# A change to a kernel

A Trainium2 kernel in Tile for eight cores. Each change is traced through the code before it is run; then its result is given, and at the end why.

## The inputs

From the reference program:

~~~python
kernel_name = 'mk_seq_preln_d1_jaxref_r4_07a966'
~~~

The reference program's inputs, by name, type and shape, before any split over the cores:

~~~text
L0_attn_x: bfloat16 [4, 512, 512]
L0_attn_Wq: bfloat16 [512, 512]
L0_attn_bq: bfloat16 [512]
L0_attn_Bq: bfloat16 [16, 512]
L0_attn_Aq: bfloat16 [512, 16]
L0_attn_Wk: bfloat16 [512, 512]
L0_attn_bk: bfloat16 [512]
L0_attn_Bk: bfloat16 [16, 512]
L0_attn_Ak: bfloat16 [512, 16]
L0_attn_Wv: bfloat16 [512, 512]
L0_attn_bv: bfloat16 [512]
L0_attn_Bv: bfloat16 [16, 512]
L0_attn_Av: bfloat16 [512, 16]
L0_attn_Wo: bfloat16 [512, 512]
L0_attn_bo: bfloat16 [512]
L0_attn_Bo: bfloat16 [16, 512]
L0_attn_Ao: bfloat16 [512, 16]
L0_ffn_w_gate: bfloat16 [512, 2048]
L0_ffn_w_up: bfloat16 [512, 2048]
L0_ffn_w_down: bfloat16 [2048, 512]
~~~

## The kernel

This version passes the check below.

~~~python
from concourse import mybir
import concourse.bass as bass
from concourse.libnrt import PhysicalAddress, get_dma_mask_from_physical
from concourse.replica_groups import logical_to_physical_core_id
from concourse.masks import make_identity
BF = mybir.dt.bfloat16
F32 = mybir.dt.float32
ALU = mybir.AluOpType
ACTF = mybir.ActivationFunctionType
AX = mybir.AxisListType
Pool = mybir.EngineType.Pool
def input_shard_spec():
    s = {"L0_attn_x": (("core_a", "core_b"), None, None)}
    for n in "qkv":
        s["L0_attn_W" + n] = ("hbm", None)
        s["L0_attn_A" + n] = ("hbm", None)
        s["L0_attn_b" + n] = ("hbm",)
    return s
def _peer(arm, r):
    base = arm.logical - arm.logical % 8
    phys = logical_to_physical_core_id(base + r, arm.node_id_4)
    pa = PhysicalAddress.from_phys(phys, node_id=arm.node_id_4)
    return pa, get_dma_mask_from_physical(arm.pa.phys, phys)
def kernel(tc, ins, outs):
    nc = tc.nc
    out = outs[0]
    g = lambda n: ins["L0_attn_" + n]
    PE, DVE, ACT, GP, SP = nc.tensor, nc.vector, nc.scalar, nc.gpsimd, nc.sync
    SCALE = 32 ** -0.5
    U32 = mybir.dt.uint32
    U16 = mybir.dt.uint16
    with tc.sbuf_pool(name="c", bufs=1) as cp, tc.sbuf_pool(name="w", bufs=2) as wp, tc.psum_pool(name="ps", bufs=1) as pp:
        T = lambda shape, name, dt=BF: cp.tile(shape, dt, name=name)
        psA = lambda shape, name, dt=F32: pp.tile(shape, dt, name=name, tag="A", bufs=2)
        psS = lambda shape, name, dt=F32: pp.tile(shape, dt, name=name, tag="S", bufs=3)
        psV = lambda shape, name, dt=F32: pp.tile(shape, dt, name=name, tag="V", bufs=1)
        wn = T([128, 3, 2, 512], "wn")
        xnat = T([128, 4, 512], "xnat")
        bnat = T([96, 512], "bnat")
        bon = T([16, 512], "bon")
        boT = T([128, 4, 16], "boT")
        anat = T([128, 3, 2, 16], "anat")
        bcol = T([128, 3, 2, 1], "bcol")
        won = T([128, 4, 512], "won")
        aon = T([128, 4, 16], "aon")
        aoT = T([33, 512], "aoT")
        rcv = T([128, 2, 256], "rcv")
        every = T([128, 8, 2, 512], "every")
        ident = T([128, 128], "ident")
        ones = T([128, 512], "ones")
        neg1 = T([128, 128], "neg1")
        ax = T([128, 3, 2, 128], "ax")
        stt = T([128, 4, 32], "stt")
        toT = T([33, 256], "toT")
        mcs = [T([128, 128], "mc%d" % i) for i in range(3)]
        zero = lambda eng, ap: eng.memset(ap.bitcast(U32), 0)
        DVE.memset(ones[:], 1.0)
        zero(DVE, bnat[:])
        make_identity(nc, ident[:])
        GP.memset(neg1[:], -1.0)
        half = T([128, 4, 2], "half", F32)
        GP.memset(half[:, :, 0:1], -0.5)
        GP.memset(half[:, :, 1:2], 0.5)
        epst = T([128, 1], "epst", F32)
        GP.memset(epst[:], 1e-5)
        zero(GP, ax[:])
        zero(GP, stt[:])
        for m in mcs:
            zero(GP, m[:])
        zero(GP, rcv[:])
        zero(GP, every[:])
        zero(GP, aoT[0:32, :])
        zero(GP, toT[0:32, :])
        GP.memset(toT[32:33, :], 1.0)
        pid = SP.partition_id()
        h = pid % 2
        ACT.dma_start(out=wn[:, 0], in_=g("Wq")[:, :].rearrange("(t p) d -> p t d", p=128))
        xr = g("x")[0]
        SP.dma_start(out=xnat[:, 0:2], in_=xr[bass.ds((1 - h) * 256, 256), :].rearrange("(t p) d -> p t d", p=128))
        SP.dma_start(out=xnat[:, 2:4], in_=xr[bass.ds(h * 256, 256), :].rearrange("(t p) d -> p t d", p=128))
        for i, n in enumerate("qkv"):
            SP.dma_start(out=bnat[(0, 16, 64)[i]:(0, 16, 64)[i] + 16, :], in_=g("B" + n)[:, :])
        SP.dma_start(out=wn[:, 1], in_=g("Wk")[:, :].rearrange("(t p) d -> p t d", p=128))
        for i, n in enumerate("qkv"):
            SP.dma_start(out=anat[:, i], in_=g("A" + n)[:, :].rearrange("(t p) r -> p t r", p=128))
        SP.dma_start(out=wn[:, 2], in_=g("Wv")[:, :].rearrange("(t p) d -> p t d", p=128))
        for i, n in enumerate("qkv"):
            SP.dma_start(out=bcol[:, i], in_=g("b" + n)[:].rearrange("(t p o) -> p t o", p=128, o=1))
        SP.dma_start(out=bon[:, 0:256], in_=g("Bo")[:, bass.ds(h * 256, 256)])
        SP.dma_start(out=bon[:, 256:512], in_=g("Bo")[:, bass.ds((1 - h) * 256, 256)])
        wov = g("Wo")
        SP.dma_start(out=won[:, :, 0:256], in_=wov[:, bass.ds(h * 256, 256)].rearrange("(t p) d -> p t d", p=128))
        SP.dma_start(out=won[:, :, 256:512], in_=wov[:, bass.ds((1 - h) * 256, 256)].rearrange("(t p) d -> p t d", p=128))
        SP.dma_start(out=aon[:], in_=g("Ao")[:, :].rearrange("(t p) r -> p t r", p=128))
        SP.dma_start(out=aoT[32:33, :], in_=g("bo")[:].rearrange("(o d) -> o d", o=1))
        wg = T([128, 4, 2048], "wg")
        wu = T([128, 4, 2048], "wu")
        wd = T([128, 4, 4, 512], "wd")
        wgv = ins["L0_ffn_w_gate"][:, :].rearrange("(t p) i -> p t i", p=128)
        wuv = ins["L0_ffn_w_up"][:, :].rearrange("(t p) i -> p t i", p=128)
        wdv = ins["L0_ffn_w_down"][:, :].rearrange("(b p a) d -> p b a d", p=128, a=4)
        for c in range(2):
            SP.dma_start(out=wg[:, :, c * 1024:(c + 1) * 1024], in_=wgv[:, :, c * 1024:(c + 1) * 1024])
            SP.dma_start(out=wu[:, :, c * 1024:(c + 1) * 1024], in_=wuv[:, :, c * 1024:(c + 1) * 1024])
            SP.dma_start(out=wd[:, 2 * c:2 * c + 2], in_=wdv[:, 2 * c:2 * c + 2])
        ACT.preload_act_table_set("natural_log_exp_and_others")
        with tc.collective(replica_groups=[list(range(8))], shared_outs=[every[:], rcv[:]], sems=3) as cc, tc.manual_schedule(engines={mybir.EngineType.PE, mybir.EngineType.Activation, mybir.EngineType.DVE}):
            p = psV([128, 512], "warm")
            for i in range(6):
                PE.matmul(p[:], ones[:, 0:128], ones[:], start=True, stop=True)
            wT = T([128, 4, 768], "wT")
            def wtr(i, eng):
                p = psS([128, 4, 256], "wtp", BF)
                for ot in range(2):
                    for dt in range(4):
                        PE.transpose(p[:, dt, ot * 128:ot * 128 + 128], wn[:, i, ot, dt * 128:dt * 128 + 128], ident[:])
                eng(wT[:, :, i * 256:(i + 1) * 256], p[:])
            xT = T([128, 4, 512], "xT")
            st6 = T([128, 4, 6], "st6", F32)
            mv = T([128, 4, 2], "mv", F32)
            wtr(0, ACT.copy)
            def xtr(c):
                xp = psA([128, 4, 256], "xtp", BF)
                for t in (2 * c, 2 * c + 1):
                    for dt in range(4):
                        PE.transpose(xp[:, dt, (t % 2) * 128:(t % 2) * 128 + 128], xnat[:, t, dt * 128:dt * 128 + 128], ident[:])
                    DVE.bn_stats(st6[:, t], xnat[:, t])
                for t in (2 * c, 2 * c + 1):
                    DVE.bn_aggr(mv[:, t], st6[:, t])
                ACT.copy(xT[:, :, c * 256:c * 256 + 256], xp[:])
            xtr(0)
            bT = T([128, 4, 96], "bT")
            p = psV([128, 4, 96], "btp", BF)
            for dt in range(4):
                PE.transpose(p[:, dt], bnat[:, dt * 128:dt * 128 + 128], ident[0:96, 0:96])
            ACT.copy(bT[:], p[:])
            xtr(1)
            wtr(1, DVE.tensor_copy)
            rs = T([128, 4, 2], "rs", F32)
            lnv = T([128, 4, 1], "lnv", F32)
            rhl = T([128, 4, 2], "rhl")
            ACT.activation(lnv[:], mv[:, :, 1:2], ACTF.Ln, bias=epst[:])
            rstd, std = rs[:, :, 0:1], rs[:, :, 1:2]
            ACT.activation(rstd, lnv[:], ACTF.Exp, scale=-0.5)
            ACT.activation(std, lnv[:], ACTF.Exp, scale=0.5)
            wtr(2, ACT.copy)
            DVE.tensor_copy(stt[:, :, 0:2], mv[:, :, 0:1].to_broadcast([128, 4, 2]))
            DVE.tensor_tensor(stt[:, :, 2:4], mv[:, :, 0:1].to_broadcast([128, 4, 2]), stt[:, :, 0:2], ALU.subtract)
            DVE.tensor_copy(rhl[:, :, 0:1], rstd)
            DVE.tensor_tensor(rhl[:, :, 1:2], rstd, rhl[:, :, 0:1], ALU.subtract)
            DVE.tensor_copy(stt[:, :, 4:5], std)
            DVE.tensor_tensor(stt[:, :, 5:6], std, stt[:, :, 4:5], ALU.subtract)
            lt = T([128, 512], "lt")
            lp = psA([128, 512], "ltp")
            qT = T([128, 2, 512], "qT")
            kT = T([128, 2, 512], "kT")
            v = T([128, 4, 256], "v")
            axT = T([128, 768], "axT")
            pj = {}
            def pmain(hg, i, ps):
                p = pj[hg, i] = ps([128, 512], "qkp")
                c0 = i * 256 + hg * 128
                def mm(dt):
                    PE.matmul(p[:], wT[:, dt, c0:c0 + 128], xT[:, dt], start=(dt == 0), stop=False)
                return [lambda dt=dt: mm(dt) for dt in range(4)]
            def pfin(hg, i):
                p = pj[hg, i]
                c0 = i * 256 + hg * 128
                PE.matmul(p[:], axT[:, c0:c0 + 128], lt[:], start=False, stop=True)
                DVE.tensor_tensor((qT, kT)[i][:, hg], p[:], rbc[:], ALU.mult)
            def vproj(t):
                p = psV([128, 256], "vp")
                for dt in range(4):
                    PE.matmul(p[:], xT[:, dt, t * 128:t * 128 + 128], wT[:, dt, 512:768], start=(dt == 0), stop=False)
                PE.matmul(p[:], lt[:, t * 128:t * 128 + 128], axT[:, 512:768], start=False, stop=True)
                ACT.activation(v[:, t], p[:], ACTF.Copy, scale=rs[:, t, 0:1])
            bw = psV([128, 112], "bw")
            def wsums(p, c, i):
                for ot in range(2):
                    for dt in range(4):
                        c0 = i * 256 + ot * 128
                        PE.matmul(p[:, c + ot:c + ot + 1], wT[:, dt, c0:c0 + 128], ones[:, 0:1], start=(dt == 0), stop=(dt == 3))
            wsums(bw, 96, 0)
            for dt in range(4):
                PE.matmul(bw[:, 0:96], ones[:, 0:128], bT[:, dt], start=(dt == 0), stop=(dt == 3))
            for dt in range(2):
                PE.matmul(lp[0:96, :], bT[:, dt], xT[:, dt], start=(dt == 0), stop=False)
            wsums(bw, 98, 1)
            for dt in range(2, 4):
                PE.matmul(lp[0:96, :], bT[:, dt], xT[:, dt], start=False, stop=(dt == 3))
            wsums(bw, 100, 2)
            for t in range(4):
                PE.matmul(lp[96:128, t * 128:t * 128 + 128], stt[:, t], ident[:], start=True, stop=True, tile_position=(0, 96))
            ACT.copy(lt[:], lp[:])
            p = psS([128, 512], "rbp")
            for t in range(4):
                for e in range(2):
                    PE.matmul(p[:, t * 128:t * 128 + 128], rhl[:, t, e:e + 1].to_broadcast([128, 128]), ident[:], start=(e == 0), stop=(e == 1))
            rbc = T([128, 512], "rbc", F32)
            ACT.copy(rbc[:], p[:])
            for f in pmain(0, 0, psS):
                f()
            ab = T([128, 3, 2, 16], "ab", F32)
            abs_ = T([128, 3, 2], "abs_", F32)
            wsn = T([128, 3, 2, 1], "wsn", F32)
            DVE.tensor_tensor(ab[:, 0:2], anat[:, 0:2], bw[:, 0:32].rearrange("p (w o r) -> p w o r", w=2, o=1).to_broadcast([128, 2, 2, 16]), ALU.mult)
            DVE.tensor_tensor(ab[:, 2:3], anat[:, 2:3], bw[:, 64:80].rearrange("p (w o r) -> p w o r", w=1, o=1).to_broadcast([128, 1, 2, 16]), ALU.mult)
            DVE.tensor_reduce(abs_[:], ab[:], AX.X, ALU.add)
            for w, r in ((0, 0), (1, 16), (0, 32), (1, 48), (2, 64)):
                GP.tensor_scalar(ax[:, w, :, r:r + 16], anat[:, w], 0.5, 0.0, ALU.mult, ALU.add)
            GP.tensor_copy(ax[:, :, :, 100:102], bcol[:].to_broadcast([128, 3, 2, 2]))
            def axstep(n, w0, w1, wsp):
                w = slice(w0, w1)
                if n == 0:
                    DVE.scalar_tensor_tensor(wsn[:, w, :, 0], abs_[:, w], -0.5, wsp.rearrange("p (w o) -> p w o", o=2), ALU.mult, ALU.subtract)
                elif n == 1:
                    DVE.tensor_copy(ax[:, w, :, 96:97], wsn[:, w])
                elif n == 2:
                    DVE.tensor_tensor(ax[:, w, :, 97:98], wsn[:, w], ax[:, w, :, 96:97], ALU.subtract)
                elif n == 3:
                    DVE.tensor_copy(ax[:, w, :, 98:100], ax[:, w, :, 96:98])
                else:
                    p = psV([128, (w1 - w0) * 256], "axp", BF)
                    for i in range(w0, w1):
                        for ot in range(2):
                            c0 = (i - w0) * 256 + ot * 128
                            PE.transpose(p[:, c0:c0 + 128], ax[:, i, ot], ident[:])
                    ACT.copy(axT[:, w0 * 256:w1 * 256], p[:])
            for n in range(5):
                axstep(n, 0, 3, bw[:, 96:102])
            DVE.tensor_tensor(lt[32:64, :], lp[0:32, :], lt[0:32, :], ALU.subtract)
            for f in pmain(0, 1, psS):
                f()
            pfin(0, 0)
            pfin(0, 1)
            snd = T([128, 2, 256], "snd")
            own = T([128, 2, 256], "own")
            UN = [(0, 0), (1, 0), (0, 1), (1, 1), (2, 0), (2, 1), (3, 0), (3, 1)]
            st = {}
            def S(u, j):
                qt, hg = UN[u]
                s = psS([128, 512], "s")
                r = slice(32 * j, 32 * j + 32)
                PE.matmul(s[:], qT[r, hg, qt * 128:qt * 128 + 128], kT[r, hg, :], start=True, stop=True)
                DVE.tensor_reduce(mcs[u % 3][:, 32 * j:32 * j + 1], s[:], AX.X, ALU.max)
            def mx(u, nf):
                mf = psS([128, 512], "mf")
                for i in range(nf):
                    PE.matmul(mf[:, 128:512], ones[:, 0:128], ones[:, 0:384], start=True, stop=True)
                mp = mf[:, 0:64].bitcast(BF)
                PE.transpose(mp, mcs[u % 3][:], ident[:])
                st[u, "m"] = wp.tile([128, 1, 128], BF, name="mT", bufs=3)
                ACT.copy(st[u, "m"][:, 0], mp)
            def fill(n):
                mf = psS([128, 512], "mf")
                for i in range(n):
                    PE.matmul(mf[:, 128:512], ones[:, 0:128], ones[:, 0:384], start=True, stop=True)
            def ST(u, pr, extra):
                qt, hg = UN[u]
                a = psA([128, 2, 4, 128], "a")
                m = st[u, "m"]
                for e in range(2):
                    j = 2 * pr + e
                    PE.matmul(a[:, e], neg1[32 * j:32 * j + 1, :], m[32 * j:32 * j + 1].to_broadcast([1, 4, 128]), start=True, stop=False, skip_group_check=True)
                for f in extra:
                    f()
                for kt in range(4):
                    for e in range(2):
                        j = 2 * pr + e
                        r = slice(32 * j, 32 * j + 32)
                        PE.matmul(a[:, e, kt], kT[r, hg, kt * 128:kt * 128 + 128], qT[r, hg, qt * 128:qt * 128 + 128], start=False, stop=(kt == 3), skip_group_check=True)
                P = wp.tile([128, 2, 4, 128], BF, name="P", bufs=4)
                st[u, pr] = P
                ACT.activation(P[:], a[:], ACTF.Exp, scale=SCALE)
            def PV(u):
                qt, hg = UN[u]
                ov = psV([128, 2, 128], "ov")
                for kt in range(4):
                    for j in range(4):
                        r = slice(32 * j, 32 * j + 32)
                        c0 = hg * 128 + 32 * j
                        PE.matmul(ov[r, 0], v[:, kt, c0:c0 + 32], st[u, j // 2][:, j % 2, kt], start=(kt == 0), stop=(kt == 3), tile_position=(0, 32 * j), skip_group_check=True)
                    for j in range(4):
                        r = slice(32 * j, 32 * j + 32)
                        PE.matmul(ov[r, 1], ones[:, 0:32], st[u, j // 2][:, j % 2, kt], start=False, stop=(kt == 3), tile_position=(0, 32 * j), skip_group_check=True)
                ls = wp.tile([128, 128], F32, name="ls")
                rc = wp.tile([128, 128], F32, name="rc")
                ACT.activation(ls[:], ov[:, 1], ACTF.Ln)
                ACT.activation(rc[:], ls[:], ACTF.Exp, scale=-1.0)
                st[u, "o"] = ov, rc
            def PVmul(u):
                qt, hg = UN[u]
                ov, rc = st[u, "o"]
                dst = (snd, own)[qt // 2]
                DVE.tensor_tensor(dst[:, hg, (qt % 2) * 128:(qt % 2) * 128 + 128], ov[:, 0], rc[:], ALU.mult)
            woT = T([128, 4, 512], "woT")
            def wotr(c):
                p = psS([128, 2, 512], "wop", BF)
                for dd in range(2):
                    for ot in range(4):
                        dt = 2 * c + dd
                        PE.transpose(p[:, dd, ot * 128:ot * 128 + 128], won[:, ot, dt * 128:dt * 128 + 128], ident[:])
                ACT.copy(woT[:, 2 * c:2 * c + 2], p[:])
            def aotr():
                p = psS([16, 512], "aop", BF)
                for ot in range(4):
                    PE.transpose(p[:, ot * 128:ot * 128 + 128], aon[:, ot], ident[:])
                ACT.activation(aoT[0:16, :], p[:], ACTF.Copy, scale=0.5)
                p = psS([128, 4, 16], "bop", BF)
                for dt in range(4):
                    PE.transpose(p[:, dt], bon[:, dt * 128:dt * 128 + 128], ident[0:16, 0:16])
                ACT.copy(boT[:], p[:])
            src = lambda dt: own[:, dt] if dt < 2 else rcv[:, dt - 2]
            x1 = T([128, 2, 512], "x1", F32)
            xn2 = T([128, 2, 512], "xn2")
            x2T = T([128, 4, 256], "x2T")
            s2 = T([128, 2, 6], "s2", F32)
            mv2 = T([128, 2, 2], "mv2", F32)
            r2 = T([128, 2, 1], "r2", F32)
            def oproj(t):
                tk = slice(t * 128, t * 128 + 128)
                p = psV([16, 128], "top")
                for dt in range(4):
                    PE.matmul(p[:], boT[:, dt], src(dt)[:, tk], start=(dt == 0), stop=(dt == 3))
                ACT.copy(toT[0:16, tk], p[:])
                p = psS([128, 512], "op")
                for dt in range(4):
                    PE.matmul(p[:], src(dt)[:, tk], woT[:, dt], start=(dt == 0), stop=False)
                PE.matmul(p[:], toT[:, tk], aoT[:], start=False, stop=True)
                DVE.tensor_tensor(x1[:, t], p[:], xnat[:, 2 + t], ALU.add)
                DVE.bn_stats(s2[:, t], x1[:, t])
                DVE.bn_aggr(mv2[:, t], s2[:, t])
                GP.tensor_scalar(r2[:, t], mv2[:, t, 1:2], 1e-5, 0.0, ALU.add, ALU.add)
                GP.tensor_tensor(r2[:, t], r2[:, t], half[:, 0, 0:1], ALU.pow)
            def ln2(t):
                DVE.tensor_scalar(xn2[:, t], x1[:, t], mv2[:, t, 0:1], r2[:, t], ALU.subtract, ALU.mult)
            def x2tr(t):
                tk = slice(t * 128, t * 128 + 128)
                p = psV([128, 4, 128], "x2p", BF)
                for dt in range(4):
                    PE.transpose(p[:, dt], xn2[:, t, dt * 128:dt * 128 + 128], ident[:])
                (ACT.copy if t else DVE.tensor_copy)(x2T[:, :, tk], p[:])
            hs = T([128, 2, 4, 4, 128], "hs")
            pdl = {}
            def gu(t, b):
                tk = slice(t * 128, t * 128 + 128)
                pd = psA([128, 2, 4, 128], "pd")
                for i, w in enumerate((wg, wu)):
                    for a in range(4):
                        for dt in range(4):
                            PE.matmul(pd[:, i, a], w[:, dt, b * 512 + a:b * 512 + 512:4], x2T[:, dt, tk], start=(dt == 0), stop=(dt == 3))
                pdl[t, b] = pd
            def gv(t, b):
                pd = pdl[t, b]
                W = lambda n, k: wp.tile([128, k, 128], BF, name=n)
                sg, hh, ha, mk, hi, lo, th = W("sg", 4), W("hh", 4), W("ha", 4), W("mk", 4), W("hi", 2), W("lo", 2), W("th", 2)
                ACT.activation(sg[:], pd[:, 0], ACTF.Silu)
                DVE.tensor_tensor(hh[:], sg[:], pd[:, 1], ALU.mult)
                DVE.tensor_scalar(ha[:].bitcast(U16), hh[:].bitcast(U16), 0x7FFF, None, ALU.bitwise_and)
                pend.append((t, b, hh, ha, mk, hi, lo, th))
            pend = []
            def sel():
                if not pend:
                    return
                t, b, hh, ha, mk, hi, lo, th = pend.pop(0)
                DVE.tensor_tensor(hi[:], ha[:, 0:2], ha[:, 2:4], ALU.max)
                DVE.tensor_tensor(lo[:], ha[:, 0:2], ha[:, 2:4], ALU.min)
                DVE.tensor_tensor(th[:, 0], hi[:, 0], hi[:, 1], ALU.min)
                DVE.tensor_tensor(th[:, 1], lo[:, 0], lo[:, 1], ALU.max)
                DVE.tensor_tensor(th[:, 0], th[:, 0], th[:, 1], ALU.max)
                DVE.tensor_tensor(mk[:], ha[:], th[:, 0:1].to_broadcast([128, 4, 128]), ALU.is_ge)
                DVE.tensor_tensor(hs[:, t, b], hh[:], mk[:], ALU.mult)
            mine = T([128, 2, 512], "mine")
            ov_ = out[:, :, :].rearrange("b l d -> (b l) d").rearrange("(r t p) d -> p r t d", r=8, p=128)
            def down(t, b):
                if b == 0:
                    st["d", t] = psS([128, 512], "dp")
                p = st["d", t]
                for a in range(4):
                    PE.matmul(p[:], hs[:, t, b, a], wd[:, b, a], start=(b == 0 and a == 0), stop=(b == 3 and a == 3))
                if b < 3:
                    return
                DVE.tensor_tensor(mine[:, t], p[:], x1[:, t], ALU.add)
                for arm in tc.SwitchCoreId([Pool]):
                    r = arm.logical % 8
                    if r:
                        pa, mask = _peer(arm, 0)
                        cc.remote_dma(every[:, r, t], mine[:, t], remote_sem=cc.sems[1 + t], pid=pa.pnc, routing_id=pa.rid, dma_engine_mask=mask)
                    else:
                        tot = 0
                        for q in range(1, 8):
                            phys = logical_to_physical_core_id(arm.logical - arm.logical % 8 + q, arm.node_id_4)
                            tot += get_dma_mask_from_physical(phys, arm.pa.phys).bit_count()
                        cc.wait_inc(cc.sems[1 + t], tot, acquire=[every[:, :, t]])
                SP.dma_start(out=ov_[:, 0, t], in_=mine[:, t])
                SP.dma_start(out=ov_[:, 1:4, t], in_=every[:, 1:4, t])
                (ACT if t else SP).dma_start(out=ov_[:, 4:8, t], in_=every[:, 4:8, t])
            f = pmain(1, 0, psA)
            for x in f:
                x()
            S(0, 0)
            S(0, 1)
            wotr(0)
            S(0, 2)
            pfin(1, 0)
            f = pmain(1, 1, psA)
            f[0]()
            f[1]()
            S(0, 3)
            f[2]()
            f[3]()
            S(1, 2)
            mx(0, 0)
            S(1, 3)
            pfin(1, 1)
            fill(4)
            ST(0, 0, [])
            vproj(0)
            fill(2)
            S(1, 0)
            vproj(1)
            S(1, 1)
            fill(2)
            ST(0, 1, [lambda: S(2, 2)])
            vproj(2)
            fill(2)
            S(2, 3)
            vproj(3)
            mx(1, 6)
            S(2, 0)
            wotr(1)
            S(2, 1)
            for u in range(1, 8):
                n = u < 6
                if u == 7:
                    oproj(0)
                ST(u, 0, ([lambda: S(u + 2, 2)] if n else []) + ([lambda: PVmul(u - 2)] if 1 < u < 7 else []) + ([lambda: S(u + 2, 3)] if n else []))
                if u < 7:
                    mx(u + 1, 5 if u < 3 else 3)
                else:
                    fill(2)
                ST(u, 1, [lambda j=j: S(u + 2, j) for j in (0, 1)] if n else [])
                PV(u - 1)
                if u == 4:
                    aotr()
                if u == 5:
                    for arm in tc.SwitchCoreId([Pool]):
                        r = arm.logical % 8
                        pa, mask = _peer(arm, r ^ 1)
                        cc.remote_dma(rcv[:], snd[:], remote_sem=cc.sems[0], pid=pa.pnc, routing_id=pa.rid, dma_engine_mask=mask)
                        cc.wait_inc(cc.sems[0], mask.bit_count(), acquire=[rcv[:]])
                if u >= 6:
                    PVmul(u - 1)
                if u == 7:
                    ln2(0)
            fill(2)
            x2tr(0)
            PV(7)
            ACT.preload_act_table_set("silu_and_others")
            PVmul(7)
            gu(0, 0)
            oproj(1)
            gu(0, 1)
            gv(0, 0)
            ln2(1)
            gu(0, 2)
            gv(0, 1)
            sel()
            gu(0, 3)
            x2tr(1)
            gv(0, 2)
            sel()
            down(0, 0)
            gu(1, 0)
            gv(0, 3)
            sel()
            down(0, 1)
            gu(1, 1)
            gv(1, 0)
            sel()
            sel()
            down(0, 2)
            gu(1, 2)
            gv(1, 1)
            sel()
            down(0, 3)
            gv(1, 2)
            sel()
            gu(1, 3)
            gv(1, 3)
            sel()
            for b in range(4):
                down(1, b)
~~~

## The check

Each version is built for the chip and then run in the instruction-level simulator with its race detector on. The run must end, and the outputs must be finite and agree with the reference within bounds. A version can fail by a data race, a semaphore race, a deadlock, NaN or inf, wrong values, a read of memory that it has not written, or a refusal by the build. The simulator fills memory that was never written with NaN and refuses most reads of bytes that still belong to an earlier tile. Tile gives a tile its slot at its first write; tiles of one tag take their slots in the order in which the code first writes them, while other ready work may be reordered; a deadlock over slots is found when the kernel is built. The race detector takes semaphore waits and drains, with what follows from them, as order. Queue order serves between TensorE's matmuls and transposes, except in the row-tile case below; on another engine it does not order a compute instruction's write after an earlier compute instruction's read, whatever the distance. It also counts as data races, when nothing orders them, two engines on one PSUM bank and 32-partition quadrant, reads included; two matmuls from different row tiles of one tiling mode into one bank and quadrant; and two Pool instructions in which different Q7 cores both read or both write the same 16 partitions, the cores being counted from each operand's start partition. A wait on an engine's compute instruction covers its earlier compute instructions. Most reads of SBUF or PSUM bytes last written under another tensor's name are refused, padding included.

## Change 1, to the kernel above

~~~diff
--- before.py
+++ after.py
@@ -317,6 +317,7 @@
             s2 = T([128, 2, 6], "s2", F32)
             mv2 = T([128, 2, 2], "mv2", F32)
             r2 = T([128, 2, 1], "r2", F32)
+            l2 = T([128, 1], "l2", F32)
             def oproj(t):
                 tk = slice(t * 128, t * 128 + 128)
                 p = psV([16, 128], "top")
@@ -330,9 +331,13 @@
                 DVE.tensor_tensor(x1[:, t], p[:], xnat[:, 2 + t], ALU.add)
                 DVE.bn_stats(s2[:, t], x1[:, t])
                 DVE.bn_aggr(mv2[:, t], s2[:, t])
-                GP.tensor_scalar(r2[:, t], mv2[:, t, 1:2], 1e-5, 0.0, ALU.add, ALU.add)
-                GP.tensor_tensor(r2[:, t], r2[:, t], half[:, 0, 0:1], ALU.pow)
+                if t:
+                    GP.tensor_scalar(r2[:, t], mv2[:, t, 1:2], 1e-5, 0.0, ALU.add, ALU.add)
+                    GP.tensor_tensor(r2[:, t], r2[:, t], half[:, 0, 0:1], ALU.pow)
             def ln2(t):
+                if not t:
+                    ACT.activation(l2[:], mv2[:, t, 1:2], ACTF.Ln, bias=epst[:])
+                    ACT.activation(r2[:, t], l2[:], ACTF.Exp, scale=-0.5)
                 DVE.tensor_scalar(xn2[:, t], x1[:, t], mv2[:, t, 0:1], r2[:, t], ALU.subtract, ALU.mult)
             def x2tr(t):
                 tk = slice(t * 128, t * 128 + 128)
@@ -432,15 +437,19 @@
             S(2, 1)
             for u in range(1, 8):
                 n = u < 6
-                if u == 7:
-                    oproj(0)
                 ST(u, 0, ([lambda: S(u + 2, 2)] if n else []) + ([lambda: PVmul(u - 2)] if 1 < u < 7 else []) + ([lambda: S(u + 2, 3)] if n else []))
                 if u < 7:
                     mx(u + 1, 5 if u < 3 else 3)
-                else:
-                    fill(2)
+                if u == 6:
+                    PV(5)
+                    PVmul(5)
+                if u == 7:
+                    oproj(0)
                 ST(u, 1, [lambda j=j: S(u + 2, j) for j in (0, 1)] if n else [])
-                PV(u - 1)
+                if u == 7:
+                    ln2(0)
+                if u != 6:
+                    PV(u - 1)
                 if u == 4:
                     aotr()
                 if u == 5:
@@ -449,43 +458,39 @@
                         pa, mask = _peer(arm, r ^ 1)
                         cc.remote_dma(rcv[:], snd[:], remote_sem=cc.sems[0], pid=pa.pnc, routing_id=pa.rid, dma_engine_mask=mask)
                         cc.wait_inc(cc.sems[0], mask.bit_count(), acquire=[rcv[:]])
-                if u >= 6:
-                    PVmul(u - 1)
-                if u == 7:
-                    ln2(0)
-            fill(2)
-            x2tr(0)
+            PVmul(6)
             PV(7)
             ACT.preload_act_table_set("silu_and_others")
+            x2tr(0)
             PVmul(7)
             gu(0, 0)
+            gv(0, 0)
+            sel()
             oproj(1)
             gu(0, 1)
-            gv(0, 0)
+            gv(0, 1)
             ln2(1)
+            sel()
             gu(0, 2)
-            gv(0, 1)
+            gv(0, 2)
+            x2tr(1)
             sel()
             gu(0, 3)
-            x2tr(1)
-            gv(0, 2)
+            gv(0, 3)
             sel()
             down(0, 0)
             gu(1, 0)
-            gv(0, 3)
+            gv(1, 0)
             sel()
             down(0, 1)
             gu(1, 1)
-            gv(1, 0)
-            sel()
+            gv(1, 1)
             sel()
             down(0, 2)
             gu(1, 2)
-            gv(1, 1)
+            gv(1, 2)
             sel()
             down(0, 3)
-            gv(1, 2)
-            sel()
             gu(1, 3)
             gv(1, 3)
             sel()
~~~

### Trace

1. Hunks in order.
 - Hunk 1: adds `l2 = T([128, 1], "l2", F32)`, 4 bytes per partition, SBUF pool "c".
 - Hunk 2: for t = 0 the two GP instructions writing `r2[:, 0]` go; `ln2(0)` gains ACT Ln into `l2` and ACT Exp into `r2[:, 0]`.
 - Hunk 3: in the loop, `oproj(0)` moves from before `ST(7, 0)` to after it, replacing `fill(2)`; `PV(5)` and `PVmul(5)` move before `ST(6, 1)`; `ln2(0)` moves after `ST(7, 1)` and before `PV(6)`. Tags V, S, A, buffers `own`, `x1`, `mv2`, `r2`.
 - Hunk 4: after the loop the order becomes `PVmul(6)`, `PV(7)`, the table preload, `x2tr(0)`, `PVmul(7)`; one `fill(2)` goes (tag S). The gate/up tail is re-ordered: `gv` follows its own `gu`, and `sel`, `x2tr(1)`, `down` shift.

2. Operands of `l2` and `r2`. `ACT.activation(l2[:], mv2[:, t, 1:2], ACTF.Ln, bias=epst[:])` reads SBUF fp32 [128, 1] with a per-partition bias, the same form as the earlier `lnv` activation. `mv2[:, 0]` is written by `DVE.bn_aggr` in `oproj(0)`, which precedes `ln2(0)`; `epst` is memset at the top. Exp with scale -0.5 gives (var + 1e-5)^-0.5, the same quantity as the former `pow` by `half[:, 0, 0:1]` = -0.5. `r2[:, 0]` is written under its own name before `DVE.tensor_scalar` reads it. Ln and Exp are both in the set preloaded before; the Trainium skill's ScalarE page names `natural_log_exp_and_others` as holding both. The silu preload comes after `PV(7)`, whose Ln and Exp are the last of that set. This closes.

3. PSUM budget. Tag A is [128, 2, 4, 128] fp32 = 4096 bytes, two banks, times 2 = 4 banks. Tag S is 2048 bytes times 3 = 3 banks. Tag V is 2048 bytes at most, bufs=1, one bank. That makes 8 banks, unchanged. So V has exactly one slot, and each V tile must be finished with by all its readers before the next V tile is first written.

4. V sequence at u = 5 and 6. At u = 5 the extras of `ST(5, 0)` run `PVmul(3)`, then `PV(4)` writes a new `ov`. At u = 6, `1 < u < 7` holds, so `ST(6, 0)` runs `PVmul(4)`, which frees the slot. `mx(7, 3)` uses tag S. `PV(5)` takes V and reads `st[5, 0]` and `st[5, 1]`, both made at u = 5. `PVmul(5)` reads `ov` and frees V. `ST(6, 1)` then makes a P tile; the four live slots are (5,0), (5,1), (6,0), (6,1), bufs=4, and it needs only the tile of `(4, 1)` gone, whose reader `PV(4)` is earlier. Closes.

5. u = 7. `ST(7, 0)` has no extras. `oproj(0)` reads `own[:, dt, 0:128]`, that is qt = 2, units 4 and 5, written by `PVmul(4)` and `PVmul(5)`, both now before it. It reads `rcv`, whose `cc.wait_inc` with acquire is issued at u = 5. Its `psV([16, 128], "top")` needs V after `PVmul(5)`: earlier, good. ACT's copy into `toT` frees V. `op` takes a tag S slot; the earlier `mf` and `s` tiles have readers earlier in the code. `ST(7, 1)` takes the second A slot. `ln2(0)`: ACT waits for `bn_aggr`, which waits for PE's `op`, which waits for the ACT copy already issued. No backward edge. `PV(6)` then takes V, with `top` already read. Closes.

6. Immediately after the loop: `PVmul(6)` on DVE reads `ov(6)` and frees V; `PV(7)` writes `ov(7)` into V. Closes.

7. Next lines: `ACT.preload_act_table_set("silu_and_others")`, `x2tr(0)`, `PVmul(7)`. In `x2tr`, `p = psV([128, 4, 128], "x2p", BF)` is a V tile, first written by `PE.transpose(p[:, dt], ...)`. Which accessors must finish before V is free? `ov(7)` is written by PE in `PV(7)`, read by ACT's Ln of `ov[:, 1]`, and read by DVE in `PVmul(7)`: `DVE.tensor_tensor(dst[...], ov[:, 0], rc[:], ALU.mult)`. That last read is issued after `x2tr(0)` in the code.

8. Could the DVE simply run `PVmul(7)` in the meantime? `x2tr(0)` ends with `(ACT.copy if t else DVE.tensor_copy)(x2T[:, :, tk], p[:])`; with t = 0 that is `DVE.tensor_copy`, and it stands on the DVE before `PVmul(7)`. The region is opened with `tc.manual_schedule(engines={PE, Activation, DVE})`, so DVE work is held to written order. The chain is then:
 - the PE transposes into `x2p` wait for V, that is for `PVmul(7)`;
 - `DVE.tensor_copy` from `x2p` waits for the PE transposes;
 - `PVmul(7)` waits behind `DVE.tensor_copy` on the DVE.
This is a cycle of three, on every core and every schedule.

9. Could the two V tiles swap order, or could a second slot help? Tiles of a tag are first written in code order, so `ov(7)` precedes `x2p`, and bufs=1 leaves no second slot. In the version before, `x2tr(0)` came before `PV(7)`, with `ov(6)` already consumed by `PVmul(6)`, and `PVmul(7)` followed `PV(7)` with no V tile between. The swap of `PV(7)` and `x2tr(0)` is what creates the cycle. Had t been 1, the ACT copy would not help either: PE would still wait for `PVmul(7)`, though DVE would then be free to reach it; the deciding fact is the DVE copy.

10. Remaining tail. Every `gu(t, b)` is followed by `gv(t, b)` before two further A tiles are requested, so A does not jam. Each of the eight `gv` calls has one `sel` after it, and `pend` is drained in order. `down(0, 0)` follows the `sel` of (0, 0); `down(0, 3)` follows that of (0, 3); the final `down(1, b)` follow the last `sel`. `oproj(1)` takes V for `top` after `x2p`, and reads `own[:, :, 128:256]` from `PVmul(6)` and `PVmul(7)`. `x2tr(1)` follows `ln2(1)` and precedes `gu(1, 0)`. Nothing further here.

11. Weighing. The arithmetic, operands and table sets hold, and the u = 6 and u = 7 moves respect the single V slot. The cycle of steps 7 and 8 is certain wherever DVE keeps code order, and is a slot deadlock, met when the kernel is built, before any value is computed. The only doubt is whether the builder would move the ready `PVmul(7)` ahead of the copy, which the manual schedule naming DVE speaks against. The forecast is a deadlock over tag V between `x2tr(0)` and `PVmul(7)`.

Verdict before the run: it deadlocks (chance of passing: 5 in 100).

### Result

The version deadlocked.

~~~text
concourse.bass_interp.DeadlockException: Deadlock detected!
Tile x2p_2176 (needed by I-2177, InstMatmult from kernel.py::346) is waiting for a slot of tag 'V' of pool 'ps' (bufs=1); all of that tag's slots are held by ov_2138.
If the tiles on a line above must be live at the same time, raise bufs= for their tag or give some of them another tag.
Core 0, ins I-2178, InstMatmult from kernel.py::346 deadlocked waiting for instruction I-2177, InstMatmult from kernel.py::346 to start in instruction I-2178
Core 0, ins I-2179, InstMatmult from kernel.py::346 deadlocked waiting for instruction I-2178, InstMatmult from kernel.py::346 to start in instruction I-2179
Core 0, ins I-2181, InstTensorCopy from kernel.py::347 deadlocked waiting for instruction I-2178, InstMatmult from kernel.py::346 to complete in instruction I-2181
Core 0, ins I-2181, InstTensorCopy from kernel.py::347 deadlocked waiting for instruction I-2180, InstMatmult from kernel.py::346 to complete in instruction I-2181
Core 0, ins I-2181, InstTensorCopy from kernel.py::347 deadlocked waiting for instruction I-2179, InstMatmult 
~~~

## Trying a fix

Steps 7 and 8 found this fault. The held `ov_2138` is the tile of `PV(7)`; `x2p_2176`, I-2177 and I-2178 are from `x2tr(0)`, whose DVE copy is I-2181. `PVmul(7)`, the slot's last reader, must stand before `x2tr(0)`.

~~~diff
--- before.py
+++ after.py
@@ -462,6 +462,6 @@
             PV(7)
             ACT.preload_act_table_set("silu_and_others")
+            PVmul(7)
             x2tr(0)
-            PVmul(7)
             gu(0, 0)
             gv(0, 0)
~~~

`PVmul(7)` waits only for `PV(7)` and its ACT work, then frees V for `x2p`; the DVE copy follows. `top` of `oproj(1)` takes V after that copy, and `x2tr(1)` comes later still. No tile is added, so PSUM stays at 8 banks. In the new tail each `gv` precedes the reuse of its A slot and has one `sel`. The remaining risk is a fault hidden in that tail or in the Ln and Exp form of `r2`, which looks small. Chance of passing: 93 in 100.

The patched version passed the check.

The run confirms that `PVmul(7)` ahead of `x2tr(0)` cures the deadlock; the patched version was not run on a chip. All of the change but one line order stays; the transposes cannot overlap `PVmul(7)`. "must stand before `x2tr(0)`" is too strong: the first kernel passed with `x2tr(0)` before `PV(7)` and `PVmul(7)` last. Giving `x2p` a tag S slot is another possible cure.

## Why change 1 failed

A tile keeps its slot until all its accessors are done, which is how Tile releases tiles; with `bufs=1` the next tile of the tag waits for them all. The code gives the DVE order, since `tc.manual_schedule` names DVE. In the first kernel `x2tr(0)` stood after `PVmul(6)` and before `PV(7)`, so V was free for `x2p`.

On a chip. The build stops while the instructions are being ordered, so no program exists and nothing reaches a chip.

The trace in hindsight. The forecast was right, and steps 7 and 8 decided it. One step is false. Step 9 says "the ACT copy would not help either: PE would still wait for `PVmul(7)`". PE would indeed wait, but with an ACT copy no DVE instruction of `x2tr(0)` would stand before `PVmul(7)`; `PVmul(7)` needs only `PV(7)` and its `rc`, both issued earlier, so the cycle would be gone (not run). The step's own closing clause concedes this. The bank count of 4 + 3 + 1 = 8 holds, and the patched version leaves it as it was. The result settles step 11's doubt: the builder did not move `PVmul(7)` ahead of the copy.

To carry over. When a change reorders work under a manual schedule, find for each tag the older tile whose slot each new tile takes; with `bufs=1` it is the tile just before. No access of the older tile may wait, through data, slots or the written order of any engine, for an instruction that depends on the new tile. Writing all accesses of the older tile before the new tile's first write is one way to ensure this, but it is not required.
